# A change to a kernel

A Trainium2 kernel in Tile for eight cores. Each change is traced through the code before it is run; then its result is given, and at the end why.

## The inputs

From the reference program:

~~~python
kernel_name = 'mk_prb_d2_jaxref_r4_4f7185'
~~~

The reference program's inputs, by name, type and shape, before any split over the cores:

~~~text
L0_attn_x: bfloat16 [16, 512, 256]
L0_attn_Wq: bfloat16 [1024, 256]
L0_attn_Wk: bfloat16 [1024, 256]
L0_attn_Wv: bfloat16 [1024, 256]
L0_attn_Wa: bfloat16 [1024, 256]
L0_attn_ba: bfloat16 [1024]
L0_attn_Wb: bfloat16 [16, 256]
L0_attn_bb: bfloat16 [16]
L0_attn_Wg: bfloat16 [1024, 256]
L0_attn_Wo: bfloat16 [256, 1024]
L0_attn_qcw: bfloat16 [1024, 1, 4]
L0_attn_qcb: bfloat16 [1024]
L0_attn_kcw: bfloat16 [1024, 1, 4]
L0_attn_kcb: bfloat16 [1024]
L0_attn_vcw: bfloat16 [1024, 1, 4]
L0_attn_vcb: bfloat16 [1024]
L0_attn_ln_w: bfloat16 [64]
L0_attn_ln_b: bfloat16 [64]
L0_ffn_W_base: bfloat16 [256, 256]
L0_ffn_b_base: bfloat16 [256]
L0_ffn_gate_W: bfloat16 [10, 256]
L0_ffn_gate_b: bfloat16 [10]
L0_ffn_lora_down: bfloat16 [10, 4, 256]
L0_ffn_lora_up: bfloat16 [10, 256, 4]
L1_attn_w_qkv: bfloat16 [256, 768]
L1_attn_b_qkv: bfloat16 [768]
L1_attn_w_out: bfloat16 [256, 256]
L1_attn_b_out: bfloat16 [256]
L1_ffn_kernel: bfloat16 [256, 256]
L1_ffn_bias: bfloat16 [256]
L1_ffn_a: bfloat16 [256, 16]
L1_ffn_b: bfloat16 [16, 256]
~~~

## The kernel

This version passes the check below. Parts that the changes do not touch are left out, as marked.

~~~python
import math
from contextlib import ExitStack
import ml_dtypes
import numpy as np
import concourse.bass as bass
import concourse.tile as tile
from concourse import mybir
from concourse.kernels.custom_comms.mesh import tile_mesh_allgather_device
BF = mybir.dt.bfloat16
F32 = mybir.dt.float32
ALU = mybir.AluOpType
ACT = mybir.ActivationFunctionType
AX = mybir.AxisListType
def input_shard_spec():
    return {"L0_attn_x": (("core_a", "core_b", "hbm"), None, None)}
def _constants():
# ... lines 17 to 35 left out
    c["ones"] = np.ones((128, 128))
    tt = np.arange(32)
    c["mask"] = np.concatenate([t[:, None] < tt[None, :], t[:, None] <= tt[None, :]], 1).astype(np.float32)
# ... lines 39 to 47 left out
    c["one16"] = (p % 32 == 16).astype(np.float32)[:, None]
    blk = np.zeros((128, 128), np.float32)
    for q in range(4):
        blk[32 * q:32 * q + 16, 32 * q + 16] = 1.0
    c["blk"] = blk
    off, cols, n = {}, [], 0
    for k, v in c.items():
        off[k] = (n, v.shape[1])
# ... lines 56 to 61 stand in the diff
    with ExitStack() as es:
        ctx = es.enter_context
        const = ctx(tc.tile_pool(name="const", bufs=1))
        keep = ctx(tc.tile_pool(name="keep", bufs=1))
        mm = nc.tensor.matmul
        tt = nc.vector.tensor_tensor
        tcopy = nc.vector.tensor_copy
        wpool = ctx(tc.tile_pool(name="wT", bufs=1))
        lnp = ctx(tc.tile_pool(name="lnp", bufs=3))
        act = tc.alloc_tile_pool(name="act", bufs=1)
        wtmp = tc.alloc_tile_pool(name="wtmp", bufs=1)
        psj = tc.alloc_tile_pool(name="psj", bufs=6, space=bass.MemoryType.PSUM)
        pss_ = tc.alloc_tile_pool(name="pss", bufs=2, space=bass.MemoryType.PSUM)
        def job_ps():
            return psj.tile([128, 512], F32, tag="j", name="j")
        def sm(dtype=F32, n=512):
            return pss_.tile([128, n], dtype, tag="s", name="s")
        arr, off = _constants()
        ctab = nc.inline_tensor(arr, name="ctab")
        cst = const.tile([128, arr.shape[1]], BF, name="cst")
        def C(k):
            o, n = off[k]
            return cst[:, o:o + n]
        ident = C("ident")
# ... lines 86 to 93 left out
        def natural(nm, q):
            nat = wtmp.tile([128, 8, 256], BF, name="nat", tag="nat", bufs=3)
# ... lines 96 to 110 left out
        cw = const.tile([128, 3, 8, 4], BF, name="cw")
        cb_bf = const.tile([128, 3, 8], BF, name="cb_bf")
        for i, nm in ((1, "k"), (2, "v"), (0, "q")):
# ... lines 114 to 117 left out
        cb = const.tile([128, 3, 8], F32, name="cb")
# ... lines 119 to 123 left out
        def transposed(nm, pool):
            dst = wT[nm] = pool.tile([128, 2, 1024], BF, name=f"{nm}T")
# ... lines 126 to 142 left out
        mv = lnp.tile([128, 8, 2], F32, name="mv", bufs=1)
# ... lines 144 to 146 left out
        for X in range(8):
            st = lnp.tile([128, 6], F32, tag="lnst", name="lnst")
# ... lines 149 to 160 left out
        for X in range(8):
            xf = lnp.tile([128, 256], F32, tag="xf", name="xf")
            nc.vector.tensor_scalar(xf[:], xb[:, X, :], mv[:, X, 0:1], rsx[:, X:X + 1], ALU.subtract, ALU.mult)
            xn = lnp.tile([128, 256], BF, tag="xn", name="xn")
# ... lines 165 to 174 left out
        def xl(X, k):
            return xnT[:, k, 2 * X:2 * X + 2].rearrange("p s c -> p (s c)")
        KQ = act.tile([128, 8, 16, 2, 2, 32], BF, name="KQ")
        VT = act.tile([128, 8, 16, 2, 32], BF, name="VT")
# ... lines 179 to 194 left out
        def conv(z, i, hp):
            dst = VT[:, hp] if i == 2 else KQ[:, hp, :, 1 if i == 0 else 0]
# ... lines 197 to 202 left out
        def load_small():
# ... lines 204 to 207 left out
            small = g["small"] = const.tile([66, 256], BF, name="small")
# ... lines 209 to 231 left out
            g["upT"] = wpool.tile([41, 256], BF, name="upT")
            q.dma_start(out=g["upT"][40:41, :], in_=ins["L0_ffn_b_base"].rearrange("(o e) -> o e", o=1))
            return g
        def small_weights(g):
            wbT = g["wbT"] = wpool.tile([128, 2, 256], BF, name="wbT")
            smT = g["smT"] = wpool.tile([128, 2, 66], BF, name="smT")
# ... lines 238 to 241 left out
                nc.tensor.transpose(ps[:, 512 + k * 128:512 + k * 128 + 66], g["small"][:, k * 128:(k + 1) * 128], ident[0:66, 0:66])
# ... lines 243 to 247 left out
            nc.vector.tensor_scalar(g["upT"][0:40, :], ps[0:40, 0:256], 0.25, None, ALU.mult)
        def small_proj(g):
# ... lines 250 to 255 left out
            smT = g["smT"]
            for half in range(2):
                ps = sm()
                for q in range(4):
                    X = half * 4 + q
# ... lines 261 to 281 left out
        def experts():
            lg = hlog[:, :, 40:50]
            m8 = wtmp.tile([128, 8, 8], F32, name="m8")
# ... lines 285 to 288 left out
            w12 = wtmp.tile([128, 8, 2], F32, name="w12")
# ... lines 290 to 292 left out
            e1 = wtmp.tile([128, 8, 10], F32, name="e1")
            tt(e1[:], lg, m8[:, :, 0:1].to_broadcast([128, 8, 10]), ALU.is_ge)
            e2 = wtmp.tile([128, 8, 10], F32, name="e2")
# ... lines 296 to 300 left out
            hw = wtmp.tile([128, 8, 10, 4], BF, name="hw")
# ... lines 302 to 308 left out
        def load_wo():
            natO = wtmp.tile([128, 2, 1024], BF, name="nat", tag="nat", bufs=3)
            for n in range(2):
                for u in range(2):
                    nc.sync.dma_start(out=natO[:, n].rearrange("p (h q u i) -> p u h q i", h=4, q=2, u=2)[:, u],
                                      in_=ins["L0_attn_Wo"].rearrange("(n p) (h u q i) -> n u p h q i", p=128, h=4, u=2, q=2)[n, u])
            return natO
        wo_w = wpool.tile([128, 8, 256], BF, name="wo_w")
        def prep_wo(natO):
            for half in range(2):
                ps = sm(BF, 1024)
                for q in range(4):
                    for n in range(2):
                        nc.tensor.transpose(ps[:, (q * 2 + n) * 128:(q * 2 + n + 1) * 128],
                                            natO[:, n, (half * 4 + q) * 128:(half * 4 + q + 1) * 128], ident)
                o4 = slice(half * 4, half * 4 + 4)
                nc.scalar.mul(wo_w[:, o4, :].rearrange("p a b -> p (a b)"), ps[:], 0.5)
        wq_n = keep.tile([128, 2, 768], BF, name="wq_n")
        wqk = keep.tile([128, 2, 2, 16, 32], BF, name="wqk")
        bq_row = keep.tile([1, 768], BF, name="bq_row")
        bqk = keep.tile([128, 2, 4], F32, name="bqk")
        VA = keep.tile([128, 8, 16, 32], BF, name="VA")
        wo_n = keep.tile([128, 4, 256], BF, name="wo_n")
# ... lines 332 to 337 stand in the diff
            q.dma_start(out=bq_row[:], in_=ins["L1_attn_b_qkv"].rearrange("(o e) -> o e", o=1))
            nc.gpsimd.memset(wo_n[:], 0.0)
            for h in range(4):
                q.dma_start(out=wo_n[32 * h:32 * h + 16], in_=ins["L1_attn_w_out"].rearrange("(g h d) c -> h d g c", h=4, d=16)[h])
            q.dma_start(out=fb[0:1, :], in_=ins["L1_attn_b_out"].rearrange("(o e) -> o e", o=1))
            q.dma_start(out=fb[1:2, :], in_=ins["L1_ffn_bias"].rearrange("(o e) -> o e", o=1))
            l1g["kn"] = wtmp.tile([128, 2, 256], BF, name="kn")
            q.dma_start(out=l1g["kn"][:], in_=ins["L1_ffn_kernel"].rearrange("(k p) c -> p k c", p=128))
            l1g["an"] = wtmp.tile([128, 2, 16], BF, name="an")
            q.dma_start(out=l1g["an"][:], in_=ins["L1_ffn_a"].rearrange("(k p) c -> p k c", p=128))
            l1g["bn"] = wtmp.tile([16, 256], BF, name="bn")
            q.dma_start(out=l1g["bn"][:], in_=ins["L1_ffn_b"][:, :])
            nc.gpsimd.memset(wqk[:], 0.0)
            for k in range(2):
                for c in range(2):
                    nc.gpsimd.tensor_copy(wqk[:, k, c, :, 0:16], wq_n[:, k, c * 256:(c + 1) * 256].rearrange("p (h d) -> p h d", d=16))
            bqt = wtmp.tile([128, 2, 4], BF, name="bqt")
            nc.gpsimd.memset(bqt[:], 0.0)
            for h in range(4):
                q.dma_start(out=bqt[32 * h:32 * h + 16], in_=ins["L1_attn_b_qkv"].rearrange("(c g h d) -> h d c g", c=3, g=4, h=4)[h, :, 0:2])
# ... lines 358 to 361 left out
        def quantize():
# ... lines 363 to 378 left out
            kq = wtmp.tile([128, 512], F32, name="kq")
# ... lines 380 to 386 left out
            aT = wtmp.tile([16, 256], BF, name="aT")
# ... lines 388 to 419 left out
        for j, (i, nm, hp) in enumerate(jobs):
# ... lines 421 to 429 left out
        ba_row, lnf, wbT, upT = g["ba"], g["lnf"], g["wbT"], g["upT"]
# ... lines 431 to 437 left out
        psp = tc.alloc_tile_pool(name="psp", bufs=4, space=bass.MemoryType.PSUM)
        pso_ = tc.alloc_tile_pool(name="pso", bufs=2, space=bass.MemoryType.PSUM)
        x1 = keep.tile([128, 8, 256], F32, name="x1")
        xn1c = keep.tile([128, 2, 16, 64], BF, name="xn1c")
        lp = tc.alloc_tile_pool(name="loop", bufs=2)
        eba = lp.tile([128, 512], F32, name="eba", bufs=1)
        ps = pso_.tile([128, 512], F32, tag="po", name="po_")
# ... lines 445 to 450 left out
        def po_(dtype=F32, n=512):
# ... lines 452 to 454 left out
        P = [dict() for _ in range(17)]
# ... lines 456 to 459 left out
        def prep_a(c):
            d = P[c]
            def f0():
                ps = d["t_a"] = pp()
                for k in range(2):
                    for par in range(2):
                        r = slice(par * 64, par * 64 + 64)
                        mm(ps[r, :], lhsT=xnT[:, k, c], rhs=wT["Wa"][:, k, par * 512:(par + 1) * 512], start=k == 0, stop=k == 1, skip_group_check=True)
            def f1():
                e = d["e"] = lp.tile([128, 512], F32, tag="e", name="e")
                nc.scalar.activation(e[:], d["t_a"][:], ACT.Exp, scale=-1.0)
                (nc.gpsimd if c > 2 else nc.vector).tensor_tensor(e[:], e[:], eba[:], ALU.mult)
            def f2():
                e = d["e"]
                sp = d["sp"] = lp.tile([128, 512], BF, tag="sp", name="sp", bufs=5)
                nc.scalar.activation(sp[:], e[:], ACT.Ln, bias=1.0)
                PE = d["PE"] = lp.tile([128, 512], BF, tag="PE", name="PE", bufs=4)
                bb = bta[:, c].unsqueeze(2).to_broadcast([128, 8, 64])
                nc.gpsimd.tensor_tensor(v8(e[:]), v8(e[:]), bb, ALU.mult)
                nc.gpsimd.tensor_tensor(v8(PE[:]), v8(e[:]), bb, ALU.add)
            return [f0, f1, f2]
        def prep_al(c):
            d = P[c - 1]
            def f0():
                pal = d["t_al"] = [pp(), pp()]
                for j, s in enumerate((P[c - 1]["sp"], P[c]["sp"])):
                    for par, b in quads:
                        r, q = rows(par, b)
                        mm(pal[b][par * 64:par * 64 + 64, :], lhsT=C("mhalf")[r, :], rhs=s[r, :], start=j == 0, stop=j == 1,
                           tile_position=(q, par * 64), skip_group_check=True)
            def f1():
                al = d["al"] = lp.tile([128, 2, 512], BF, tag="al", name="al", bufs=3)
                for b in range(2):
                    nc.scalar.activation(al[:, b], d["t_al"][b][:], ACT.Exp)
            return [f0, f1]
        def token_major(dst, src, rhs):
            for hp in range(8):
                for par, b in quads:
                    r, q = rows(par, b)
                    pr = slice(par * 64, par * 64 + 64)
                    mm(dst[r, hp * 64:(hp + 1) * 64], lhsT=src(pr, hp, b), rhs=rhs(pr, hp, b), start=hp == 0, stop=hp == 7,
                       tile_position=(par * 64, q), skip_group_check=True)
        def prep_k(c):
            d = P[c]
            def f0():
                d["t_k"] = pp()
                token_major(d["t_k"], lambda pr, hp, b: KQ[pr, hp, c, 0, b, :], lambda pr, hp, b: ident[pr, pr])
            def f1():
                Kt = d["Kt"] = lp.tile([128, 512], BF, tag="Kt", name="Kt", bufs=4)
                nc.scalar.copy(Kt[:], d["t_k"][:])
            return [f0, f1]
        def prep_g(c):
            d = P[c]
            def f0():
                d["t_g"] = pp()
                token_major(d["t_g"], lambda pr, hp, b: KQ[pr, hp, c, 0, b, :], lambda pr, hp, b: KQ[pr, hp, c, :, b, :])
            def f1():
                G = d["G"] = lp.tile([128, 8, 2, 32], BF, tag="G", name="G", bufs=4)
                tt(G[:].rearrange("p h c t -> p h (c t)"), v8(d["t_g"][:]), maskv, ALU.mult)
            return [f0, f1]
        def prep_px(c):
            d = P[c]
            def f0():
                d["t_x"] = pp()
                mm(d["t_x"][:], lhsT=C("m_px"), rhs=d["sp"][:], start=True, stop=True)
            def f1():
                d["iP"] = lp.tile([128, 512], BF, tag="iP", name="iP")
                nc.scalar.activation(d["iP"][:], d["t_x"][:], ACT.Exp, scale=-1.0)
            return [f0, f1]
        def prep_v(c):
            d = P[c]
            def f0():
                d["t_v"] = pp()
                token_major(d["t_v"], lambda pr, hp, b: VT[pr, hp, c, b, :], lambda pr, hp, b: ident[pr, pr])
            def f1():
                w0 = d["w0"] = lp.tile([128, 512], BF, tag="w0", name="w0", bufs=3)
                nc.vector.scalar_tensor_tensor(w0[:], d["t_v"][:], -64.0, d["iP"][:], ALU.mult, ALU.mult)
            return [f0, f1]
        def prep_po(c):
            d = P[c]
            def f0():
                d["t_o"] = pp()
                mm(d["t_o"][:], lhsT=C("m_po"), rhs=d["sp"][:], start=True, stop=True)
            def f1():
                Po = d["Po"] = lp.tile([128, 512], BF, tag="Po", name="Po", bufs=4)
                nc.scalar.activation(Po[:], d["t_o"][:], ACT.Exp)
# ... lines 546 to 548 left out
        def inter(z, c, kq, R, first, last):
            for b in range(2):
                for hp in range(8):
                    for par in range(2):
                        r, q = rows(par, b)
                        pr = slice(par * 64, par * 64 + 64)
                        mm(z[r, hp * 64:(hp + 1) * 64], lhsT=KQ[pr, hp, c, kq, b, :], rhs=R[pr, b, hp * 64:(hp + 1) * 64],
                           start=first and hp == 0, stop=last and hp == 7, tile_position=(par * 64, q), skip_group_check=True)
        def intra(z, G, kq, U, first, last):
            for hp in range(8):
                for par, b in quads:
                    r, q = rows(par, b)
                    mm(z[r, hp * 64:(hp + 1) * 64], lhsT=G[r, hp, kq, :], rhs=U[r, hp * 64:(hp + 1) * 64],
                       start=first and hp == 0, stop=last and hp == 7, tile_position=(q, q), skip_group_check=True)
        def scale(c, z):
            U = lp.tile([128, 512], BF, tag="U", name="U", bufs=4)
            nc.vector.scalar_tensor_tensor(U[:], z[:], -1.0, P[c]["PE"][:], ALU.mult, ALU.mult)
            return U
        def s_base(c):
            z = P[c]["z"] = zt()
            mm(z[:], lhsT=ident, rhs=P[c]["w0"][:], start=True, stop=False, skip_group_check=True)
        def s_first(c, R):
            d = P[c]
            if R is not None:
                inter(d["z"], c, 0, R, False, False)
            d["dU"] = d["U"] = scale(c, d["z"])
        def s_iter(c, it):
            d = P[c]
# ... lines 577 to 582 stand in the diff
        def s_r0(c, R):
            d = P[c]
            d["Rp"] = [pp(), pp()]
            if R is not None:
                for b in range(2):
                    mm(d["Rp"][b][:], lhsT=ident, rhs=R[:, b, :], start=True, stop=False, skip_group_check=True)
        def s_r1(c, R):
            d = P[c]
            for hp in range(8):
                for par, b in quads:
                    r, q = rows(par, b)
                    mm(d["Rp"][b][par * 64:par * 64 + 64, hp * 64:(hp + 1) * 64], lhsT=d["Kt"][r, hp * 64:(hp + 1) * 64],
                       rhs=d["U"][r, hp * 64:(hp + 1) * 64], start=R is None and hp == 0, stop=hp == 7,
                       tile_position=(q, par * 64), skip_group_check=True)
            Rn = d["R"] = lp.tile([128, 2, 512], BF, tag="Rn", name="Rn")
            for b in range(2):
                tt(Rn[:, b], d["Rp"][b][:], d["al"][:, b], ALU.mult)
        def s_o0(c, R):
            z = P[c]["zo"] = zt()
            if R is not None:
                inter(z, c, 1, R, True, False)
        def s_o1(c, R):
            d = P[c]
            def f0():
                intra(d["zo"], d["G"], 1, d["U"], R is None, True)
            def f1():
                o_t = d["o"] = lp.tile([128, 512], BF, tag="o", name="o")
                tt(o_t[:], d["zo"][:], d["Po"][:], ALU.mult)
            def f2():
                po = d["t_ot"] = psp.tile([128, 1024], BF, tag="pp", name="pp")
                for n in range(4):
                    nc.tensor.transpose(po[:, n * 128:(n + 1) * 128], d["o"][:, n * 128:(n + 1) * 128], ident)
            def f3():
                if c % 2 == 0:
                    d["oT"] = lp.tile([128, 8, 2, 64], BF, tag="oT", name="oT")
                else:
                    d["oT"] = P[c - 1]["oT"]
                nc.scalar.copy(d["oT"][:, :, c % 2, :], d["t_ot"][:, 0:512].rearrange("p (n c) -> p n c", n=8))
            return [f0, f1, f2, f3]
        def post(X):
# ... lines 623 to 638 left out
            def var():
# ... lines 640 to 642 left out
            def rstd():
                ve = lp.tile([16, 128], F32, tag="ve", name="ve")
                nc.scalar.activation(ve[:], t["v"][0:16, 0:128], ACT.Ln, bias=epsc[0:16, 0:1])
                t["r"] = lp.tile([16, 128], BF, tag="rsd", name="rsd")
                nc.scalar.activation(t["r"][:], ve[:], ACT.Exp, scale=-0.5)
# ... lines 648 to 676 left out
            def resid():
                tt(x1[:, X, :], t["y"][:, 0:256], xb[:, X, :], ALU.add)
                st = lnp.tile([128, 6], F32, tag="lnst", name="lnst")
                nc.vector.bn_stats(st[:], x1[:, X, :])
                t["mv"] = lnp.tile([128, 2], F32, tag="mv1", name="mv1")
                nc.vector.bn_aggr(t["mv"][:], st[:])
            def rstd1():
                l1v = lnp.tile([128, 1], F32, tag="l1v", name="l1v")
                nc.scalar.activation(l1v[:], t["mv"][:, 1:2], ACT.Ln, bias=epsc[:, 2:3])
                t["l1r"] = lnp.tile([128, 1], F32, tag="l1r", name="l1r")
                nc.scalar.activation(t["l1r"][:], l1v[:], ACT.Exp, scale=-0.5)
            def xnorm():
                t["xn"] = lnp.tile([128, 256], BF, tag="xn", name="xn")
                nc.vector.tensor_scalar(t["xn"][:], x1[:, X, :], t["mv"][:, 0:1], t["l1r"][:], ALU.subtract, ALU.mult)
            def xtr():
                t["xt"] = psp.tile([128, 1024], BF, tag="pp", name="pp")
                for k in range(2):
                    nc.tensor.transpose(t["xt"][:, k * 128:(k + 1) * 128], t["xn"][:, k * 128:(k + 1) * 128], ident)
            def xev():
                nc.vector.tensor_copy(xn1c[:, :, 2 * X:2 * X + 2].rearrange("p k s c -> p k (s c)"),
                                      t["xt"][:, 0:256].rearrange("p (k c) -> p k c", k=2))
            def seq(*fs):
                def f():
                    for g in fs:
                        g()
                return f
            def none():
# ... lines 704 to 709 stand in the diff
                pend.setdefault(slot + k, []).append(f)
        def now(*pieces):
            for st in zip(*pieces):
                for f in st:
                    f()
        v0 = prep_v(0)
        now(prep_k(0), prep_g(0))
# ... lines 717 to 725 left out
        now(prep_v(1))
        now(prep_a(2))
        now(prep_al(2))
        R = None
        with tc.manual_schedule(engines={mybir.EngineType.PE, mybir.EngineType.Activation, mybir.EngineType.DVE}):
            s_base(0)
            for c in range(16):
                t0 = 4 * c
                n = c + 2 < 16
                def run(slot, *new):
                    for f in pend.pop(slot, []):
                        f()
                    for p in new:
                        p[0]()
                        add(slot + 1, p[1:])
                s_first(c, R)
# ... lines 742 to 746 left out
                run(t0, *new)
                s_iter(c, 0)
                new = []
                if c + 3 < 16:
                    new.append(prep_a(c + 3))
                if n:
                    new += [prep_k(c + 2), prep_px(c + 2)]
                run(t0 + 1, [lambda: s_o0(c, R)], *new)
                s_iter(c, 1)
# ... lines 756 to 762 stand in the diff
            for slot in range(64, 64 + 30):
                for f in pend.pop(slot, []):
                    f()
            assert not pend
        lp.release()
        act.release()
# ... lines 769 to 779 stand in the diff
            return pq.tile([128, 512], F32, tag="q", name="q512")
        x1b = l1.tile([128, 2, 4, 256], F32, name="x1b")
        xn1b = l1.tile([128, 2, 2, 512], BF, name="xn1b")
        for b in range(2):
            for xo in range(2):
                for s in range(2):
                    o = xo * 64 + s * 32
                    (nc.sync if s else nc.gpsimd).dma_start(out=x1b[o:o + 32, b], in_=x1[s * 64 + b * 32:s * 64 + b * 32 + 32].rearrange("p (k o) d -> p k o d", o=2)[:, :, xo])
            for k in range(2):
                nc.gpsimd.tensor_copy(xn1b[:, k, b].rearrange("p (c t) -> p c t", c=16), xn1c[:, k, :, b * 32:b * 32 + 32])
        OT = l1.tile([128, 4, 2, 512], BF, name="OT")
# ... lines 791 to 796 stand in the diff
                r = slice(32 * j, 32 * j + 32)
                for k in range(2):
                    mm(ps[r, 0:256], lhsT=xn1c[:, k, kt * 4 + j, b * 32:b * 32 + 32], rhs=wq_n[:, k, 512:768], start=k == 0, stop=False,
                       tile_position=(0, 32 * j), skip_group_check=True)
            mm(ps[:, 0:256], lhsT=ones_row, rhs=bq_row[:, 512:768], start=False, stop=True, skip_group_check=True)
            tcopy(VA[:, b * 4 + kt, :, 0:16], ps[:, 0:256].rearrange("p (h d) -> p h d", d=16))
        qst = {}
        def queries_q(b, g):
            ps = q512()
            for k in range(2):
                mm(ps[:], lhsT=wqk[:, k, 0, g * 4:g * 4 + 4, :].rearrange("p h d -> p (h d)"),
                   rhs=xn1c[:, k, :, b * 32:b * 32 + 32], start=k == 0, stop=k == 1)
            qT = l1w.tile([128, 512], BF, tag="qT", name="qT", bufs=3)
            nc.vector.tensor_scalar(qT[:], ps[:], bqk[:, 0, g:g + 1], 0.25, ALU.add, ALU.mult)
            absq = l1w.tile([128, 512], BF, tag="absq", name="absq", bufs=3)
            nc.vector.scalar_tensor_tensor(absq[:], qT[:], -1.0, qT[:], ALU.mult, ALU.max)
# ... lines 813 to 829 left out
        pieces = [(0, 0, 512), (1, 0, 256), (1, 256, 128), (1, 384, 128)]
        steps = [(pc, g, kp, hh) for pc in pieces for g in range(4) for kp in range(pc[2] // 128) for hh in range(2)]
        sc_, ex_, acc = {}, {}, {}
        def score(u):
            (b, q0, qn), g, kp, hh = steps[u]
            n = 512 // qn
            pss = sc_[u] = psc.tile([128, 2, n, qn], F32, tag="sc", name="sc")
            for j in range(n):
                kt = kp * n + j
# ... lines 839 to 847 left out
        def weigh(u):
            pc, g, kp, hh = steps[u]
            b, q0, qn = pc
            n = 512 // qn
            if kp == 0 and hh == 0:
                acc["po"] = pav.tile([128, 512], F32, tag="po", name="po")
            po = acc["po"]
            for j in range(n):
                kt = kp * n + j
                for h2 in range(2):
                    h = hh * 2 + h2
                    mm(po[32 * h:32 * h + 32, 0:qn], lhsT=VA[:, b * 4 + kt, g * 4 + h, :], rhs=ex_[u][:, h2, j], start=kt == 0, stop=kt == 3,
                       tile_position=(0, 32 * h), skip_group_check=True)
            if kp == 4 // n - 1 and hh == 1:
                tcopy(OT[:, g, b, q0:q0 + qn], po[:, 0:qn])
        def sums(pc):
            b, q0, qn = pc
            pr = q512(pc == pieces[3])
            for g in range(4):
                mm(pr[:, 0:qn], lhsT=C("gs")[:, g * 128:(g + 1) * 128], rhs=OT[:, g, b, q0:q0 + qn], start=g == 0, stop=g == 3)
# ... lines 868 to 873 stand in the diff
                pb = q512(pc == pieces[3])
                mm(pb[:, 0:qn], lhsT=C("bc")[:, g * 128:(g + 1) * 128], rhs=acc[pc, "rc"][:, 0:qn], start=True, stop=True)
                o = OT[:, g, b, q0:q0 + qn]
                tt(o, o, pb[:, 0:qn], ALU.mult)
        def finish_a(b, kt):
            py = acc["y", b, kt] = q512()
            tk = slice(kt * 128, (kt + 1) * 128)
            for k in range(2):
                mm(py[:, 0:256], lhsT=xn1b[:, k, b, tk], rhs=weff[:, k, :], start=k == 0, stop=False)
            mm(py[:, 0:256], lhsT=C("ones")[0:2, :], rhs=fb[:], start=False, stop=False)
        def finish_b(b, kt):
            py = acc["y", b, kt]
# ... lines 886 to 905 stand in the diff
        def query_at(b, g, q, k, f):
            at(q, queries_q, b, g)
            at(k, queries_k, b, g)
            at(f, queries_b, b, g)
        at(1, queries_k, 0, 1)
        at(2, values, 0, 2)
        at(3, values, 0, 3)
        at(5, queries_b, 0, 1)
        query_at(0, 2, 6, 7, 11)
        query_at(0, 3, 9, 12, 16)
        for kt, v in enumerate((8, 13, 15, 17)):
            at(v, values, 1, kt)
        query_at(1, 0, 10, 14, 18)
# ... lines 919 to 924 stand in the diff
        for kt in range(4):
            at(44 + kt, finish, 0, kt)
        at(47, send, pieces[0])
        at(49, sums, pieces[1])
        for g in range(4):
            at(52 + g, normalize, pieces[1], [g])
        at(56, finish, 1, 0)
        at(57, finish, 1, 1)
        at(57, send, pieces[1])
        at(58, sums, pieces[2])
        for g in range(4):
            at(60 + g // 2, normalize, pieces[2], [g])
        at(62, finish, 1, 2)
        at(62, send, pieces[2])
        at(63, finish_a, 1, 3)
# ... lines 940 to 944 left out
        with tc.manual_schedule(engines={mybir.EngineType.PE, mybir.EngineType.Activation}):
            score(0)
            score(1)
            for kt in range(2):
                values(0, kt)
# ... lines 950 to 956 left out
                    f()
                if v + 1 < nv:
                    score(2 * v + 2)
                    score(2 * v + 3)
                for f in side.get(2 * v + 1, []):
                    f()
            weigh(2 * nv - 2)
# ... lines 964 to 968 stand in the diff
~~~

## The check

Each version is built for the chip and then run in the instruction-level simulator with its race detector on. The run must end, and the outputs must be finite and agree with the reference within bounds. A version can fail by a data race, a semaphore race, a deadlock, NaN or inf, wrong values, a read of memory that it has not written, or a refusal by the build. The simulator fills memory that was never written with NaN and refuses most reads of bytes that still belong to an earlier tile. Tile gives a tile its slot at its first write; tiles of one tag take their slots in the order in which the code first writes them, while other ready work may be reordered; a deadlock over slots is found when the kernel is built.

## Change 1, to the kernel above

~~~diff
--- before.py
+++ after.py
@@ -56,6 +56,315 @@
         n += v.shape[1]
         cols.append(v)
     return np.concatenate(cols, 1).astype(ml_dtypes.bfloat16), off
+def _exact(tc, ins, out, cst, off, upT, wq_n, weff, fb):
+    nc = tc.nc
+    mm = nc.tensor.matmul
+    tt = nc.vector.tensor_tensor
+    tcopy = nc.vector.tensor_copy
+    xk = nc.dram_tensor("xk", [512, 32, 129], F32)
+    xva = nc.dram_tensor("xva", [512, 4, 32, 32], F32)
+    xo = nc.dram_tensor("xo", [512, 4, 32, 16], F32)
+    xz = [nc.dram_tensor(f"xz{i}", [2, 515, 1024], F32) for i in range(3)]
+    def C(k):
+        o, n = off[k]
+        return cst[:, o:o + n]
+    with ExitStack() as es:
+        fx = es.enter_context(tc.tile_pool(name="fx", bufs=1))
+        fp = es.enter_context(tc.tile_pool(name="fp", bufs=4, space=bass.MemoryType.PSUM))
+        def ps():
+            return fp.tile([128, 512], F32, tag="p", name="fps")
+        cur = [fx]
+        def tl(shape, nm, dtype=F32):
+            return cur[0].tile(shape, dtype, tag=nm, name=nm)
+        idf = tl([128, 128], "idf")
+        tcopy(idf[:], C("ident"))
+        eps = tl([128, 1], "eps")
+        nc.vector.memset(eps[:], 1e-5)
+        ones = C("ones")
+        def transpose(dst, src):
+            p = ps()
+            n, m = src.shape[0], src.shape[1]
+            nc.tensor.transpose(p[0:m, 0:n], src, idf[0:n, 0:n])
+            tcopy(dst, p[0:m, 0:n])
+        def bcast(vec, n, nm):
+            row = tl([1, 4096], "brow", BF)
+            nc.sync.dma_start(out=row[:, 0:n], in_=vec)
+            dst = tl([128, n], nm)
+            for o in range(0, n, 512):
+                w = min(512, n - o)
+                p = ps()
+                mm(p[:, 0:w], lhsT=ones[0:1, :], rhs=row[:, o:o + w], start=True, stop=True)
+                tcopy(dst[:, o:o + w], p[:, 0:w])
+            return dst
+        def weights(w, n, nm):
+            dst = tl([128, 2, n * 128], nm)
+            for j in range(n):
+                nat = tl([128, 256], "wnat", BF)
+                nc.sync.dma_start(out=nat[:], in_=w[j * 128:(j + 1) * 128, :])
+                natf = tl([128, 256], "wnatf")
+                tcopy(natf[:], nat[:])
+                for k in range(2):
+                    transpose(dst[:, k, j * 128:(j + 1) * 128], natf[:, k * 128:(k + 1) * 128])
+            return dst
+        def rstd(dst, var, scale=1.0):
+            nc.scalar.activation(dst, var, ACT.Ln, bias=eps[:], scale=scale)
+            nc.scalar.activation(dst, dst, ACT.Exp, scale=-0.5)
+        def layernorm(src, dst, dT, m):
+            st = tl([128, 6], "st")
+            nc.vector.bn_stats(st[:], src)
+            mv = tl([128, 2], "mv")
+            nc.vector.bn_aggr(mv[:], st[:])
+            r = tl([128, 1], "rs")
+            rstd(r[:], mv[:, 1:2])
+            nc.vector.tensor_scalar(dst, src, mv[:, 0:1], r[:], ALU.subtract, ALU.mult)
+            for k in range(2):
+                transpose(dT[:, k, m, :], dst[:, k * 128:(k + 1) * 128])
+        def sigmoid(dst, src):
+            nc.scalar.activation(dst, src, ACT.Tanh, scale=0.5)
+            nc.vector.tensor_scalar(dst, dst, 0.5, 0.5, ALU.mult, ALU.add)
+        xt = tl([128, 8, 256], "xt")
+        xT = tl([128, 2, 8, 128], "xT")
+        xn = tl([128, 256], "xn")
+        for m in range(8):
+            b, q = m // 4, m % 4
+            xl = tl([128, 256], "xl", BF)
+            nc.sync.dma_start(out=xl[:], in_=ins["L0_attn_x"][b, q * 128:(q + 1) * 128, :])
+            tcopy(xt[:, m], xl[:])
+            layernorm(xt[:, m], xn[:], xT, m)
+        def project(wt, m, dst):
+            for h in range(2):
+                p = ps()
+                for k in range(2):
+                    mm(p[:], lhsT=xT[:, k, m, :], rhs=wt[:, k, h * 512:(h + 1) * 512], start=k == 0, stop=k == 1)
+                tcopy(dst[:, h * 512:(h + 1) * 512], p[:])
+        hl = tl([128, 8, 66], "hl")
+        x1 = tl([128, 8, 256], "x1f")
+        x1T = tl([128, 2, 8, 128], "x1T")
+        first = ExitStack()
+        cur[0] = first.enter_context(tc.tile_pool(name="f1", bufs=1))
+        zero = tl([3, 1024], "zero")
+        nc.vector.memset(zero[:], 0.0)
+        z = tl([128, 1024], "z")
+        acc = tl([128, 1024], "acc")
+        tmp = tl([128, 1024], "tmp")
+        def put_va(src, m, o):
+            b, q = m // 4, m % 4
+            v = src.rearrange("p (h q i) -> p q h i", q=4, i=16)
+            for iq in range(4):
+                nc.sync.dma_start(out=xva[q * 128:(q + 1) * 128, iq, b * 16:(b + 1) * 16, o:o + 16], in_=v[:, iq])
+        for i, nm in enumerate("kqv"):
+            wt = weights(ins[f"L0_attn_W{nm}"], 8, "wt")
+            for b in range(2):
+                nc.sync.dma_start(out=xz[i][b, 0:3, :], in_=zero[:])
+            for m in range(8):
+                project(wt, m, z)
+                nc.sync.dma_start(out=xz[i][m // 4, 3 + (m % 4) * 128:131 + (m % 4) * 128, :], in_=z[:])
+            cwb = bcast(ins[f"L0_attn_{nm}cw"].rearrange("(o c) u r -> o (c u r)", o=1), 4096, "cwb")
+            cwv = cwb[:].rearrange("p (c r) -> p c r", r=4)
+            cbb = bcast(ins[f"L0_attn_{nm}cb"].rearrange("(o c) -> o c", o=1), 1024, "cbb")
+            for m in range(8):
+                b, q = m // 4, m % 4
+                for r in range(4):
+                    nc.sync.dma_start(out=z[:], in_=xz[i][b, q * 128 + r:q * 128 + r + 128, :])
+                    if r:
+                        tt(tmp[:], z[:], cwv[:, :, r], ALU.mult)
+                        tt(acc[:], acc[:], tmp[:], ALU.add)
+                    else:
+                        tt(acc[:], z[:], cwv[:, :, r], ALU.mult)
+                tt(acc[:], acc[:], cbb[:], ALU.add)
+                nc.scalar.activation(tmp[:], acc[:], ACT.Silu)
+                if nm == "v":
+                    put_va(tmp[:], m, 0)
+                else:
+                    if nm == "k":
+                        nc.vector.tensor_scalar(tmp[:], tmp[:], 0.125, None, ALU.mult)
+                    nc.sync.dma_start(out=xk[q * 128:(q + 1) * 128, b * 16:(b + 1) * 16, i * 64:(i + 1) * 64],
+                                      in_=tmp[:].rearrange("p (h j) -> p h j", j=64))
+        wt = weights(ins["L0_attn_Wa"], 8, "wt")
+        bab = bcast(ins["L0_attn_ba"].rearrange("(o c) -> o c", o=1), 1024, "cbb")
+        for m in range(8):
+            project(wt, m, z)
+            tt(z[:], z[:], bab[:], ALU.add)
+            sigmoid(tmp[:], z[:])
+            put_va(tmp[:], m, 16)
+        small = tl([66, 256], "small", BF)
+        nc.sync.dma_start(out=small[0:16], in_=ins["L0_attn_Wb"][:, :])
+        nc.sync.dma_start(out=small[16:56], in_=ins["L0_ffn_lora_down"].rearrange("e r d -> (e r) d"))
+        nc.sync.dma_start(out=small[56:66], in_=ins["L0_ffn_gate_W"][:, :])
+        smallf = tl([66, 256], "smallf")
+        tcopy(smallf[:], small[:])
+        smT = tl([128, 2, 66], "smT")
+        for k in range(2):
+            transpose(smT[:, k], smallf[:, k * 128:(k + 1) * 128])
+        bbb = bcast(ins["L0_attn_bb"].rearrange("(o c) -> o c", o=1), 16, "bbb")
+        gbb = bcast(ins["L0_ffn_gate_b"].rearrange("(o c) -> o c", o=1), 10, "gbb")
+        for m in range(8):
+            p = ps()
+            for k in range(2):
+                mm(p[:, 0:66], lhsT=xT[:, k, m, :], rhs=smT[:, k, :], start=k == 0, stop=k == 1)
+            tcopy(hl[:, m], p[:, 0:66])
+            tt(hl[:, m, 0:16], hl[:, m, 0:16], bbb[:], ALU.add)
+            tt(hl[:, m, 56:66], hl[:, m, 56:66], gbb[:], ALU.add)
+            sigmoid(hl[:, m, 0:16], hl[:, m, 0:16])
+            b, q = m // 4, m % 4
+            nc.sync.dma_start(out=xk[q * 128:(q + 1) * 128, b * 16:(b + 1) * 16, 128:129], in_=hl[:, m, 0:16].unsqueeze(2))
+        S = tl([128, 16, 64], "S")
+        nc.vector.memset(S[:], 0.0)
+        kq = tl([128, 129], "kq")
+        va = tl([128, 32], "va")
+        w = tl([128, 16, 64], "w")
+        er = tl([128, 16], "er")
+        ot = tl([128, 16], "ot")
+        with tc.For_i(0, 512, 1) as t:
+            for iq in range(4):
+                nc.sync.dma_start(out=kq[iq * 32:(iq + 1) * 32, :], in_=xk[bass.ds(t, 1), :, :].rearrange("o c e -> (o c) e"))
+            nc.scalar.dma_start(out=va[:], in_=xva[bass.ds(t, 1), :, :, :].rearrange("o q c e -> (o q c) e"))
+            kb = kq[:, 0:64].unsqueeze(1).to_broadcast([128, 16, 64])
+            qb = kq[:, 64:128].unsqueeze(1).to_broadcast([128, 16, 64])
+            tt(w[:], S[:], kb, ALU.mult)
+            nc.vector.tensor_reduce(er[:], w[:], axis=AX.X, op=ALU.add)
+            tt(er[:], er[:], va[:, 0:16], ALU.subtract)
+            nc.vector.tensor_scalar(er[:], er[:], kq[:, 128:129], None, ALU.mult)
+            tt(S[:], S[:], va[:, 16:32].unsqueeze(2).to_broadcast([128, 16, 64]), ALU.mult)
+            tt(w[:], kb, er[:].unsqueeze(2).to_broadcast([128, 16, 64]), ALU.mult)
+            tt(S[:], S[:], w[:], ALU.subtract)
+            tt(w[:], S[:], qb, ALU.mult)
+            nc.vector.tensor_reduce(ot[:], w[:], axis=AX.X, op=ALU.add)
+            nc.sync.dma_start(out=xo[bass.ds(t, 1), :, :, :].rearrange("o q c e -> (o q c) e"), in_=ot[:])
+        wg = weights(ins["L0_attn_Wg"], 8, "wt")
+        wb = weights(ins["L0_ffn_W_base"], 2, "wb")
+        woT = tl([128, 8, 256], "woT")
+        for r in range(2):
+            no = tl([128, 1024], "no", BF)
+            nc.sync.dma_start(out=no[:], in_=ins["L0_attn_Wo"][r * 128:(r + 1) * 128, :])
+            tcopy(z[:], no[:])
+            for n in range(8):
+                transpose(woT[:, n, r * 128:(r + 1) * 128], z[:, n * 128:(n + 1) * 128])
+        lw = bcast(ins["L0_attn_ln_w"].rearrange("(o c) -> o c", o=1), 64, "lw")
+        lb = bcast(ins["L0_attn_ln_b"].rearrange("(o c) -> o c", o=1), 64, "lb")
+        upf = tl([41, 256], "upf")
+        tcopy(upf[:], upT[:])
+        hT = tl([64, 128], "hT")
+        nc.vector.memset(hT[:], 1.0)
+        ogT = tl([128, 8, 128], "ogT")
+        mu = tl([128, 16], "mu")
+        for m in range(8):
+            b, q = m // 4, m % 4
+            for iq in range(4):
+                nc.sync.dma_start(out=z[:].rearrange("p (h q i) -> p q h i", q=4, i=16)[:, iq],
+                                  in_=xo[q * 128:(q + 1) * 128, iq, b * 16:(b + 1) * 16, :])
+            o3 = z[:].rearrange("p (h i) -> p h i", i=64)
+            t3 = tmp[:].rearrange("p (h i) -> p h i", i=64)
+            mb = mu[:].unsqueeze(2).to_broadcast([128, 16, 64])
+            nc.vector.tensor_reduce(mu[:], o3, axis=AX.X, op=ALU.add)
+            nc.vector.tensor_scalar(mu[:], mu[:], 1.0 / 64, None, ALU.mult)
+            tt(o3, o3, mb, ALU.subtract)
+            tt(t3, o3, o3, ALU.mult)
+            nc.vector.tensor_reduce(mu[:], t3, axis=AX.X, op=ALU.add)
+            rstd(mu[:], mu[:], 1.0 / 64)
+            tt(o3, o3, mb, ALU.mult)
+            tt(o3, o3, lw[:].unsqueeze(1).to_broadcast([128, 16, 64]), ALU.mult)
+            tt(o3, o3, lb[:].unsqueeze(1).to_broadcast([128, 16, 64]), ALU.add)
+            project(wg, m, acc)
+            sigmoid(acc[:], acc[:])
+            tt(z[:], z[:], acc[:], ALU.mult)
+            for n in range(8):
+                transpose(ogT[:, n], z[:, n * 128:(n + 1) * 128])
+            lg = hl[:, m, 56:66]
+            m8 = tl([128, 8], "m8f")
+            nc.vector.max(m8[:], lg)
+            w12 = tl([128, 2], "w12f")
+            tt(w12[:, 0:1], m8[:, 0:1], m8[:, 1:2], ALU.subtract)
+            nc.vector.tensor_scalar(w12[:, 1:2], w12[:, 0:1], -1.0, None, ALU.mult)
+            sigmoid(w12[:], w12[:])
+            e1 = tl([128, 10], "e1f")
+            e2 = tl([128, 10], "e2f")
+            nc.vector.tensor_scalar(e1[:], lg, m8[:, 0:1], None, ALU.is_ge)
+            nc.vector.tensor_scalar(e2[:], lg, m8[:, 1:2], None, ALU.is_ge)
+            tt(e2[:], e2[:], e1[:], ALU.subtract)
+            nc.vector.tensor_scalar(e1[:], e1[:], w12[:, 0:1], None, ALU.mult)
+            nc.vector.tensor_scalar(e2[:], e2[:], w12[:, 1:2], None, ALU.mult)
+            tt(e1[:], e1[:], e2[:], ALU.add)
+            hw = tl([128, 10, 4], "hwf")
+            tt(hw[:], hl[:, m, 16:56].rearrange("p (e r) -> p e r", r=4), e1[:].unsqueeze(2).to_broadcast([128, 10, 4]), ALU.mult)
+            transpose(hT[0:40], hw[:].rearrange("p e r -> p (e r)"))
+            p = ps()
+            for n in range(8):
+                mm(p[:, 0:256], lhsT=ogT[:, n], rhs=woT[:, n], start=n == 0, stop=False)
+            for k in range(2):
+                mm(p[:, 0:256], lhsT=xT[:, k, m, :], rhs=wb[:, k, :], start=False, stop=False)
+            mm(p[:, 0:256], lhsT=hT[0:41], rhs=upf[:], start=False, stop=True)
+            tt(x1[:, m], xt[:, m], p[:, 0:256], ALU.add)
+            layernorm(x1[:, m], xn[:], x1T, m)
+        first.close()
+        cur[0] = es.enter_context(tc.tile_pool(name="f2", bufs=1))
+        wq = tl([128, 2, 768], "wqf")
+        tcopy(wq[:], wq_n[:])
+        we = tl([128, 2, 256], "wef")
+        tcopy(we[:], weff[:])
+        won = tl([128, 2, 256], "won", BF)
+        nc.sync.dma_start(out=won[:], in_=ins["L1_attn_w_out"].rearrange("(k p) c -> p k c", p=128))
+        wo = tl([128, 2, 256], "wof")
+        tcopy(wo[:], won[:])
+        vb = bcast(ins["L1_attn_b_qkv"].rearrange("(o c) -> o c", o=1)[:, 512:768], 256, "vb")
+        qkb = tl([16, 2, 16], "qkb", BF)
+        for c in range(2):
+            nc.sync.dma_start(out=qkb[:, c], in_=ins["L1_attn_b_qkv"].rearrange("(c h d) -> c d h", c=3, d=16)[c])
+        qkf = tl([16, 2, 16], "qkf")
+        tcopy(qkf[:], qkb[:])
+        mine = tl([128, 8, 256], "fmine", BF)
+        V = tl([128, 4, 256], "V")
+        qk = tl([16, 2, 512], "qk")
+        pr = tl([128, 512], "pr")
+        pT = tl([128, 4, 128], "pT")
+        at = tl([128, 4, 256], "at")
+        aT = tl([128, 2, 128], "aTf")
+        nm = tl([128, 1], "nm")
+        rs = tl([128, 1], "rsum")
+        for b in range(2):
+            for kt in range(4):
+                p = ps()
+                for k in range(2):
+                    mm(p[:, 0:256], lhsT=x1T[:, k, b * 4 + kt, :], rhs=wq[:, k, 512:768], start=k == 0, stop=k == 1)
+                tt(V[:, kt], p[:, 0:256], vb[:], ALU.add)
+            for h in range(16):
+                for c in range(2):
+                    p = ps()
+                    for k in range(2):
+                        mm(p[0:16, :], lhsT=wq[:, k, c * 256 + h * 16:c * 256 + h * 16 + 16],
+                           rhs=x1T[:, k, b * 4:b * 4 + 4, :].rearrange("p m t -> p (m t)"), start=k == 0, stop=k == 1)
+                    nc.vector.tensor_scalar(qk[:, c], p[0:16, :], qkf[:, c, h:h + 1], None, ALU.add)
+                for qt in range(4):
+                    p = ps()
+                    mm(p[:], lhsT=qk[:, 0, qt * 128:(qt + 1) * 128], rhs=qk[:, 1], start=True, stop=True)
+                    nc.vector.reduce_max(nm[:], p[:], axis=AX.X)
+                    nc.vector.tensor_scalar(nm[:], nm[:], -0.25, None, ALU.mult)
+                    nc.scalar.activation(pr[:], p[:], ACT.Exp, bias=nm[:], scale=0.25)
+                    nc.vector.tensor_reduce(rs[:], pr[:], axis=AX.X, op=ALU.add)
+                    nc.vector.reciprocal(rs[:], rs[:])
+                    for kt in range(4):
+                        transpose(pT[:, kt], pr[:, kt * 128:(kt + 1) * 128])
+                    p = ps()
+                    for kt in range(4):
+                        mm(p[:, 0:16], lhsT=pT[:, kt], rhs=V[:, kt, h * 16:h * 16 + 16], start=kt == 0, stop=kt == 3)
+                    nc.vector.tensor_scalar(at[:, qt, h * 16:h * 16 + 16], p[:, 0:16], rs[:], None, ALU.mult)
+            for qt in range(4):
+                m = b * 4 + qt
+                for k in range(2):
+                    transpose(aT[:, k], at[:, qt, k * 128:(k + 1) * 128])
+                p = ps()
+                for k in range(2):
+                    mm(p[:, 0:256], lhsT=aT[:, k], rhs=wo[:, k], start=k == 0, stop=False)
+                for k in range(2):
+                    mm(p[:, 0:256], lhsT=x1T[:, k, m, :], rhs=we[:, k], start=False, stop=False)
+                mm(p[:, 0:256], lhsT=ones[0:2, :], rhs=fb[:], start=False, stop=True)
+                tt(mine[:, m], p[:, 0:256], x1[:, m], ALU.add)
+        every = tl([128, 8, 2048], "fevery", BF)
+        tile_mesh_allgather_device(tc, every[:], mine[:].rearrange("p m d -> p (m d)"), "R p f -> S p R f",
+                                   replica_groups=[list(range(8))])
+        o = out.rearrange("(r b) (k p) d -> b k p r d", b=2, p=128)
+        for m in range(8):
+            nc.sync.dma_start(out=o[m // 4, m % 4], in_=every[:, :, m * 256:(m + 1) * 256])
 def kernel(tc, ins, outs):
     nc = tc.nc
     out = outs[0]
@@ -332,6 +641,11 @@
         fb = keep.tile([2, 256], BF, name="fb")
         weff = keep.tile([128, 2, 256], BF, name="weff")
         l1g = {}
+        csq = keep.tile([128, 2, 16], F32, name="csq")
+        pmin = keep.tile([128, 512], BF, name="pmin")
+        nc.gpsimd.memset(pmin[:], 1.0)
+        fl = keep.tile([128, 8], F32, name="fl")
+        nc.gpsimd.memset(fl[:], 1.0)
         def load_l1():
             q = nc.gpsimd
             q.dma_start(out=wq_n[:], in_=ins["L1_attn_w_qkv"].rearrange("(k p) c -> p k c", p=128))
@@ -577,6 +891,7 @@
             intra(d["z"], d["G"], 0, d["dU"], False, it == 1)
             Un = scale(c, d["z"])
             if it == 0:
+                d["U1"] = Un
                 d["dU"] = lp.tile([128, 512], BF, tag="dU", name="dU")
                 tt(d["dU"][:], Un[:], d["U"][:], ALU.subtract)
             d["U"] = Un
@@ -704,6 +1019,22 @@
                 pass
             return [cent(0), seq(sqr(0), cent(1)), sqr(1), var, rstd, seq(spread(0), spread(1)), norm(0), norm(1), gate, none,
                     seq(out0, out1(0)), out1(4), resid, rstd1, xnorm, xtr, xev]
+        def check(c):
+            d = P[c]
+            jk = {}
+            def f0():
+                tt(pmin[:], pmin[:], d["Po"][:], ALU.min)
+                for j, s in enumerate((d["U1"], d["U"])):
+                    jk[j] = lp.tile([128, 512], BF, tag=f"jk{j}", name="jk")
+                nc.gpsimd.tensor_tensor(jk[0][:], d["U"][:], d["U1"][:], ALU.subtract)
+                nc.gpsimd.tensor_tensor(jk[0][:], jk[0][:], d["Po"][:], ALU.mult)
+                nc.gpsimd.tensor_tensor(jk[1][:], d["U"][:], d["Po"][:], ALU.mult)
+            def f1():
+                pass
+            def f2():
+                for j in range(2):
+                    nc.scalar.activation(jk[j][:], jk[j][:], ACT.Square, accum_out=csq[:, j, c:c + 1])
+            return [f0, f1, f1, f2]
         pend = {}
         def add(slot, stages):
             for k, f in enumerate(stages):
@@ -756,7 +1087,7 @@
                 run(t0 + 2, *([prep_g(c + 2)] if n else []), *([[lambda: s_r0(c, R)]] if c < 15 else []))
                 if c < 15:
                     s_r1(c, R)
-                run(t0 + 3, s_o1(c, R), *([[lambda: s_base(c + 1)]] if c < 15 else []), *([prep_v(c + 2)] if n else []))
+                run(t0 + 3, s_o1(c, R), *([[lambda: s_base(c + 1)]] if c < 15 else []), *([prep_v(c + 2)] if n else []), check(c))
                 R = P[c].get("R")
                 if c % 2:
                     pend.setdefault(t0 + 7, []).append(lambda X=c // 2, s=t0 + 7: (lambda st: (st[0](), add(s + 1, st[1:])))(post(X)))
@@ -769,11 +1100,13 @@
         pso_.release()
         psp.release()
         psz.release()
-        psc = ctx(tc.tile_pool(name="psc", bufs=3, space=bass.MemoryType.PSUM))
-        pq = ctx(tc.tile_pool(name="pq", bufs=1, space=bass.MemoryType.PSUM))
-        pav = ctx(tc.tile_pool(name="pav", bufs=1, space=bass.MemoryType.PSUM))
-        l1 = ctx(tc.tile_pool(name="l1", bufs=1))
-        l1w = ctx(tc.tile_pool(name="l1w", bufs=2))
+        l1_pools = ExitStack()
+        ctx2 = l1_pools.enter_context
+        psc = ctx2(tc.tile_pool(name="psc", bufs=3, space=bass.MemoryType.PSUM))
+        pq = ctx2(tc.tile_pool(name="pq", bufs=1, space=bass.MemoryType.PSUM))
+        pav = ctx2(tc.tile_pool(name="pav", bufs=1, space=bass.MemoryType.PSUM))
+        l1 = ctx2(tc.tile_pool(name="l1", bufs=1))
+        l1w = ctx2(tc.tile_pool(name="l1w", bufs=2))
         def q512(tail=False):
             if tail:
                 return psc.tile([128, 2, 512], F32, tag="sc", name="sc")[:, 0]
@@ -791,6 +1124,7 @@
         QA = l1.tile([128, 2, 4, 512], BF, name="QA")
         KA = l1.tile([128, 2, 4, 512], BF, name="KA")
         mine = l1.tile([128, 2, 4, 256], BF, name="mine")
+        last = l1.tile([128, 272], BF, name="last")
         def values(b, kt):
             ps = q512()
             for j in range(4):
@@ -868,6 +1202,21 @@
             rc = acc[pc, "rc"] = l1w.tile([128, 512], BF, tag="rc", name="rc")
             with nc.allow_low_precision("softmax weights are bf16"):
                 nc.vector.reciprocal(rc[:, 0:qn], pr[:, 0:qn])
+            i = pieces.index(pc)
+            ok = [l1w.tile([128, qn], BF, tag=f"ok{j}", name="ok") for j in range(2)]
+            nc.gpsimd.tensor_scalar(ok[0][:], rc[:, 0:qn], 1e30, None, ALU.is_le)
+            nc.gpsimd.tensor_scalar(ok[1][:], rc[:, 0:qn], 1e-30, None, ALU.is_ge)
+            nc.gpsimd.tensor_tensor(ok[0][:], ok[0][:], ok[1][:], ALU.mult)
+            acc[i, "ok"] = ok[0]
+        def range_flag(i):
+            nc.vector.tensor_reduce(fl[:, i:i + 1], acc[i, "ok"][:], axis=AX.X, op=ALU.min)
+        def fixed_point_flags():
+            cs = l1w.tile([128, 16], F32, tag="cs", name="cs")
+            nc.vector.tensor_scalar(cs[:], csq[:, 1], 2.0 ** -12, 1e30, ALU.mult, ALU.min)
+            tt(cs[:], csq[:, 0], cs[:], ALU.is_le)
+            nc.vector.tensor_reduce(fl[:, 4:5], cs[:], axis=AX.X, op=ALU.min)
+            nc.vector.tensor_reduce(fl[:, 5:6], pmin[:], axis=AX.X, op=ALU.min)
+            nc.vector.tensor_scalar(fl[:, 5:6], fl[:, 5:6], 1e-35, None, ALU.is_ge)
         def normalize(pc, gs):
             b, q0, qn = pc
             for g in gs:
@@ -886,20 +1235,23 @@
             tk = slice(kt * 128, (kt + 1) * 128)
             for g in range(4):
                 mm(py[:, 0:256], lhsT=OT[:, g, b, tk], rhs=wo_n[:, g, :], start=False, stop=g == 3)
-            tt(mine[:, b, kt], py[:, 0:256], x1b[:, b, kt], ALU.add)
+            tt(last[:, 0:256] if (b, kt) == (1, 3) else mine[:, b, kt], py[:, 0:256], x1b[:, b, kt], ALU.add)
         def finish(b, kt):
             finish_a(b, kt)
             finish_b(b, kt)
         def send(pc):
             b, q0, qn = pc
             n = qn // 128
-            every = l1.tile([128, 8, n * 256], BF, name=f"every{b}_{q0}")
-            tile_mesh_allgather_device(tc, every[:], mine[:, b, q0 // 128:q0 // 128 + n].rearrange("p k d -> p (k d)"),
-                                       "R p f -> S p R f", replica_groups=[list(range(8))])
+            end = pc == pieces[3]
+            w = 272 if end else n * 256
+            every = l1.tile([128, 8, w], BF, name=f"every{b}_{q0}")
+            src = last[:] if end else mine[:, b, q0 // 128:q0 // 128 + n].rearrange("p k d -> p (k d)")
+            tile_mesh_allgather_device(tc, every[:], src, "R p f -> S p R f", replica_groups=[list(range(8))])
             o = out.rearrange("(r b) (k p) d -> b k p r d", b=2, p=128)[b]
             for k in range(n):
                 for h in range(2):
                     nc.sync.dma_start(out=o[q0 // 128 + k, :, h * 4:h * 4 + 4], in_=every[:, h * 4:h * 4 + 4, k * 256:(k + 1) * 256])
+            return every
         side = {}
         def at(u, f, *a):
             side.setdefault(u, []).append(lambda: f(*a))
@@ -919,6 +1271,10 @@
         query_at(1, 1, 19, 20, 24)
         query_at(1, 2, 21, 22, 26)
         query_at(1, 3, 23, 25, 29)
+        at(32, fixed_point_flags)
+        at(43, range_flag, 0)
+        at(55, range_flag, 1)
+        at(62, range_flag, 2)
         at(34, sums, pieces[0])
         for g in range(4):
             at(39 + g, normalize, pieces[0], [g])
@@ -964,5 +1320,19 @@
             weigh(2 * nv - 1)
             sums(pieces[3])
             normalize(pieces[3], range(4))
+            range_flag(3)
+            nc.vector.tensor_reduce(last[:, 256:257], fl[:], axis=AX.X, op=ALU.min)
             finish_b(1, 3)
-        send(pieces[3])
+        every = send(pieces[3])
+        bad = l1.tile([128, 2], F32, name="bad")
+        nc.vector.tensor_reduce(bad[:, 0:1], every[:, :, 256:257].rearrange("p r o -> p (r o)"), axis=AX.X, op=ALU.min)
+        badb = l1.tile([128, 1], BF, name="badb")
+        nc.vector.tensor_scalar(badb[:], bad[:, 0:1], 0.0, None, ALU.is_le)
+        pf = psc.tile([128, 2, 512], F32, tag="sc", name="sc")
+        mm(pf[0:1, 0, 0:1], lhsT=badb[:], rhs=C("ones")[:, 0:1], start=True, stop=True)
+        cnt = keep.tile([1, 1], mybir.dt.int32, name="cnt")
+        tcopy(cnt[:], pf[0:1, 0, 0:1])
+        l1_pools.close()
+        redo = nc.values_load(cnt[0:1, 0:1], min_val=0, max_val=128)
+        with tc.If(redo != 0):
+            _exact(tc, ins, out, cst, off, upT, wq_n, weff, fb)
~~~

### Trace

1. Hunks in order.
- `_exact`: new fallback layer in fp32. It uses DRAM scratch `xk`, `xva`, `xo`, `xz`, pools `fx`, `f1`, `f2`, PSUM pool `fp` (4 bufs of one bank), a `For_i` and an allgather.
- `keep` gains `csq` [128,2,16] F32, `pmin` [128,512] BF and `fl` [128,8] F32; `pmin` and `fl` get a GpSimd memset to 1.0.
- `s_iter` keeps the first iterate as `d["U1"]`.
- `check(c)`: tags `jk0`, `jk1` in `lp`, reads of `Po`, `U`, `U1`, writes of `pmin` and `csq`. It is added to the run at `t0 + 3`.
- Late pools move to the stack `l1_pools`.
- `last` [128,272] BF in `l1`.
- `sums` gains `ok` tiles; `range_flag` and `fixed_point_flags` write `fl`.
- `finish_b` for (1,3) writes `last[:, 0:256]`.
- `send` of the last piece sends `last[:]`, width 272, and returns `every`.
- `side` gets entries at 32, 43, 55 and 62.
- Tail: flag reduce into `last[:, 256:257]`, `bad`, `badb`, `pf`, `cnt`, `values_load`, `If`.

2. Does `U1` outlive its slot? Tag `U` has `bufs=4` and takes three tiles per chunk: `s_first`, then `scale` twice. If the slots are taken in turn, for c=0 they are slots 0, 1, 2; for c=1 slots 3, 0, 1; for c=2 slots 2, 3, 0. Then `U1` of c=0 sits in slot 1 and is replaced by the third tile of c=1. `check(0)` f0 runs at slot 3, and the code writes its GpSimd reads before `s_first(1, R)`, so the new write waits on reads already issued. Those reads need only the `jk` slots. `jk0` and `jk1` have two each; the Squares of c run at slot 4c+6, and c+2 writes first at 4c+11. No circle appears for c=0, a middle c, or c=15, whose Square lands at slot 66, inside the drain of 64 to 93.

3. Is `Po` present when f0 of `check` runs at `t0 + 3`? `s_o1` f1 reads it at `t0 + 4`, and its preparation needs two slots. The printed lists for `t0 + 1` to `t0 + 3` do not hold `prep_po`, so it starts at `t0` or earlier; the exact line is among the left-out lines 742 to 746. A start at `t0` writes it at `t0 + 1`, before the read.

4. Are `pmin`, `csq` and `fl` fully written? `pmin` starts from `memset(pmin[:], 1.0)`. `csq[:, j, c:c + 1]` is written for j in 0, 1 and c in 0..15, so all 32 columns; the last write is at slot 66, and `at(32, fixed_point_flags)` belongs to the later block. `fl` columns 0 to 3 come from `range_flag`, 4 and 5 from `fixed_point_flags`, and 6 and 7 keep the memset's 1.0. Every byte has a writer.

5. Do the `ok` tiles meet their flags? The sums are at 34, 49, 58 and the end; the flags at 43, 55, 62 and after `sums(pieces[3])`. Each `ok[0]` is reduced before a second later `sums`, and the tag has two buffers. The operands are SBUF tiles, so GpSimd touches no PSUM here; `pr` is still read by VectorE only. This part holds.

6. Who writes `last`? It is declared `last = l1.tile([128, 272], BF, name="last")`: 544 bytes per partition. Its writers:
- `tt(last[:, 0:256] if (b, kt) == (1, 3) else ...)`, columns 0 to 255;
- `nc.vector.tensor_reduce(last[:, 256:257], fl[:], ...)`, column 256.

No other added line names `last`, and its declaration gives it no fill. Columns 257 to 271, fifteen bf16 values or 30 bytes per partition, have no writer.

7. Who reads those columns? In `send`, `end = pc == pieces[3]` gives `w = 272` and `src = last[:] if end else ...`. The allgather receives the whole [128,272] source and must move it into `every[:]` of [128,8,272]. So every core reads bytes 514 to 543 of each partition of `last`. `l1` is opened after `lp.release()` and `act.release()`, so those bytes are either never written or left from a released tile. Consumers use only `every[:, h * 4:h * 4 + 4, 0:256]` and column 256, so outputs do not carry the garbage; the read itself remains. It happens on every run, since the send precedes the `If` and depends on no flag.

8. Could the build refuse first? `tensor_reduce` to bf16 `last[:, 256:257]` is outside `allow_low_precision`, but the operation is a minimum, which accumulates nothing; the Trainium skill does not say how a builder treats it. PSUM: `psc` holds three two-bank tiles, `pq` and `pav` one each, eight banks; after `l1_pools.close()` pool `fp` needs four. The matmul to `pf[0:1, 0, 0:1]` takes one column of one bank, with bf16 operands on 128 partitions. `tcopy(cnt[:], ...)` reads PSUM on VectorE, which the Trainium skill's PSUM page allows, with an int32 output in SBUF. No refusal is shown.

9. Does `_exact` run or diverge? All cores reduce the same gathered flags, so the count agrees among them. With flags of 1, `badb` is 0, `redo` is 0 and the branch is skipped. Its code is still built: `fx` holds about 36 KiB per partition (`xt`, `xT`, `x1`, `x1T` at 8 KiB each and small ones), and `f1` roughly 80 KiB, with `l1`, `lp` and `act` already closed. Its matmuls use fp32 pairs or bf16 pairs, and transposes keep fp32 into an fp32 tile. An allgather and a `For_i` inside an `If` remain an uncertainty of the builder.

10. Is the output written twice without order? The fast path's output DMAs precede the `If` in the code, and the fallback writes `out` only inside it, so with flags of 1 there is one writer.

11. Weighing. The fixed-point and range flags trace cleanly. The certain fault on every schedule is the gather of `last[:]` over columns 257 to 271, which no line writes. A builder refusal over the conditional fallback or the bf16 reduce is possible but not shown. The forecast is a read of memory never written, or still held by an earlier tile, at the last send.

Verdict before the run: it reads memory that it has not written, or goes out of bounds (chance of passing: 13 in 100).

### Result

The version read memory that it had not written, or went out of bounds.

~~~text
concourse.bass_interp.WorkerFailure: Worker process crashed during simulation: 1 (exit code 1), 2 (exit code 1), 3 (exit code 1), 4 (exit code 1), 6 (exit code 1), 7 (exit code 1), 8 (exit code 1)
Worker 1 raised RuntimeError: Attempt to read data for sbuf tensor last_7601 (id: 497) accessed memory that's potentially conflicting with
- VT_287 (line 487, id: 55)
(The other workers' errors are in this exception's `raised`, and on stderr.)
~~~

## Trying a fix

Steps 6 and 7 found it: the RuntimeError names `last_7601`, read on worker 1 over bytes still charged to `VT_287`, an `act` tile. Columns 257 to 271 need a writer. A fill keeps the 272-column message; no other printed tile is sent with unwritten columns.

~~~diff
--- before.py
+++ after.py
@@ -1126,4 +1126,5 @@
         mine = l1.tile([128, 2, 4, 256], BF, name="mine")
         last = l1.tile([128, 272], BF, name="last")
+        nc.gpsimd.memset(last[:, 257:272], 0.0)
         def values(b, kt):
             ps = q512()
~~~

The memset makes `last` the owner of the tail bytes after the last use of `VT`, and the other writers cover columns 0 to 256, so the final gather reads only written data. No space is added. The build already succeeded, but the flag count, `values_load` and the conditional branch are reached only now, and a raised flag would run the untried `_exact`. A pass is likelier than not. Chance of passing: 73 in 100.

The patched version passed the check.

The run confirms the cure: with 257 to 271 filled, the last gather reads only written columns and the check passes, though the patched version was not run on a chip. The memset adds one write on GpSimd and gives up no part of the change; the 272-column message and the flag stay. The pass does not show whether the branch to `_exact` was taken, so that code is not proven. No other printed place needs the same mend.

## Why change 1 failed

The rule that decides the case is in the check: the simulator refuses most reads of bytes that still belong to an earlier tile. `l1` is opened after `act.release()`, so a column without a writer of its own keeps its earlier owner. Before the change the last send read `mine`, whose sent columns the residual add had fully written.

On a chip, stale padding would travel to the peers, but the code uses only columns 0 to 255 of `every` for `out` and column 256 for the flag.

The trace in hindsight. The forecast was right, and steps 6 and 7 decided it. Step 7 left two cases open, bytes never written and bytes left from a released tile; the message shows the second.

One sentence of the trace is too wide. Step 6 says "No other added line names `last`", yet the added `src = last[:] if end else ...` in `send` names it too; that line only reads the tile, so the count of writers stands.

The build doubts of steps 8 and 9 are settled: the failing version already reached the simulator, and the patched version passed, so the bf16 minimum and the conditional fallback were accepted. Whether the fallback was executed is not shown. Step 3 rested partly on left-out lines.

To carry over. When a send buffer is widened past its data to carry a flag, match every column that the collective reads with a writer, padding included, above all where its pool reuses released space.
